# A change to a kernel

A Trainium2 kernel in Tile. Each change is traced through the code before it is run; then its result is given, and at the end why.

## The inputs

From the reference program:

~~~python
kernel_name = 'mk_recurrent_d2_jaxref_r8_3048f7'
~~~

The reference program's inputs, by name, type and shape:

~~~text
L0_attn_x: float32 [16, 512, 128]
L0_attn_w_in: float32 [256, 128]
L0_attn_b_in: float32 [256]
L0_attn_w_a: float32 [128, 1, 32]
L0_attn_b_a: float32 [128]
L0_attn_w_b: float32 [128, 1, 32]
L0_attn_b_b: float32 [128]
L0_attn_w_out: float32 [128, 256]
L0_attn_b_out: float32 [128]
L0_ffn_wqkv: float32 [2, 128, 1536]
L0_ffn_q_scale: float32 [2, 64]
L0_ffn_k_scale: float32 [2, 64]
L0_ffn_wo: float32 [2, 512, 128]
L0_ffn_ln_g: float32 [2, 128]
L0_ffn_ln_b: float32 [2, 128]
L0_ffn_w1: float32 [2, 128, 682]
L0_ffn_b1: float32 [2, 682]
L0_ffn_w2: float32 [2, 341, 128]
L0_ffn_b2: float32 [2, 128]
L1_attn_Wq: float32 [128, 128]
L1_attn_bq: float32 [128]
L1_attn_Wk: float32 [128, 128]
L1_attn_bk: float32 [128]
L1_attn_Wv: float32 [128, 128]
L1_attn_bv: float32 [128]
L1_attn_Wo: float32 [128, 128]
L1_attn_bo: float32 [128]
L1_ffn_gamma_x: float32 [128]
L1_ffn_gamma_slot: float32 [128]
L1_ffn_slot_embeds: float32 [8, 64, 128]
L1_ffn_w1: float32 [128, 512]
L1_ffn_w2: float32 [512, 128]
~~~

## The kernel

This version passes the check below. Parts that the changes do not touch are left out, as marked.

~~~python
from contextlib import ExitStack
from functools import partial
import numpy as np
import concourse.bass as bass
import concourse.tile as tile
from concourse import mybir
from concourse.masks import make_identity
F32 = mybir.dt.float32
F32R = mybir.dt.float32r
AF = mybir.ActivationFunctionType
ALU = mybir.AluOpType
AX = mybir.AxisListType
PSUM = bass.MemoryType.PSUM
DRAM = bass.MemoryType.DRAM
T = 512
D = 128
NW = 6
WS = 96
HID = 341
CH = [(0, 128), (128, 128), (256, 85)]
BIG = 1.0e30
ISQ8 = 1.0 / float(np.sqrt(8.0))
SQ128 = float(np.sqrt(128.0))
NBUF = {
    "pr0": 1, "q0": 4, "B0": 2, "hT0": 2, "wq0": 2, "rt0": 2, "kT0": 2, "qT0": 2, "y0": 2, "lg0": 1, "wc0": 1, "o0": 1, "pt0": 1, "xi0": 3, "st0": 1,
    "sa": 4, "qka": 2,
    "sd": 6, "ond": 1,
    "sb": 2, "Db": 1, "gmb": 2, "xrb": 2, "xTb": 1, "prb": 1,
}
NPSUM = {"pq": 1, "sc": 1, "x": 1, "y": 1, "a": 1, "s1": 1, "s2": 1, "pv": 1}
TAGS = {"pq0": "pq", "pq1": "pq", "sc0": "sc", "sc1": "sc", "tr0": "x", "tr1": "y", "aA": "a", "aS1": "a", "aS2": "a", "aM": "a", "s1": "s1", "s2": "s2", "pv": "pv"}
TAIL = {
    ("aA", 2): ["tr0"], ("aA", 1): ["tr0"], ("aM", 2): ["tr1"], ("aM", 1): ["tr1"],
    ("s1", 1): ["s1", "pq0"], ("s2", 1): ["s2", "sc0"], ("s2", 2): ["s2", "sc0"],
}
TLS = True
CONV = 1.8
CONV0 = -0.2
TOT = {"C": 204.0, "P": 11.0, "L0": 93.0, "A": 24.0, "S1": 57.0, "S2": 52.6, "M": 33.0}
PLAN = [['L0', 0.0, 0.98], ['L0b', 1.4137, 0.98], ['A', 2.6025, 0.5], ['S1', 3.27875, 0.9696], ['S2', 3.73, 0.98], ['M', 3.2785282551938075, 0.95]]
def tables():
    f = np.float32
    half = np.arange(0, 64, 2, dtype=f)
    inv = f(1.0) / f(10000.0) ** (half / f(64))
    t = np.arange(T, dtype=f)
    fr = t[:, None] * inv[None, :]
    base = (half + f(0.4 * 64)) / f(1.4 * 64)
    power = (t - f(T // 2)) / f(32.0)
    sc = base[None, :] ** power[:, None]
    cos, sin = np.cos(fr), np.sin(fr)
    rot = np.stack(
        [
            np.concatenate([cos * sc, cos * sc], 1),
            np.concatenate([-sin * sc, sin * sc], 1),
            np.concatenate([cos / sc, cos / sc], 1),
            np.concatenate([-sin / sc, sin / sc], 1),
        ]
    ).astype(f)
    theta = f(10000.0) ** (-np.arange(0, 8, 2, dtype=f) / f(8))
    fr = t[:, None] * theta[None, :]
    rm = np.concatenate([np.cos(fr), np.sin(fr)], 1).astype(f)
    c, s = rm[:, ::2], rm[:, 1::2]
    rope = np.stack(
        [
            np.concatenate([c, s], 1),
            np.concatenate([-s, c], 1),
            np.concatenate([-c, -s], 1),
            np.concatenate([s, -c], 1),
        ]
    ).astype(f)
    tau = np.arange(64)[:, None]
    kap = np.arange(128)[None, :]
    ok = (kap >= tau) & (kap <= tau + 64)
    m = np.where(ok, 0.0, -BIG).astype(f)
    m0 = np.where(ok & (kap >= 64), 0.0, -BIG).astype(f)
    mask = np.zeros((128, 2, 128), f)
    col = np.ones((128, 1), f)
    col[85] = 0.0625
    for p in range(2):
        mask[:64, p] = m0 if p == 0 else m
        mask[64:, p] = m
    rot = np.ascontiguousarray(rot.reshape(4, 4, 128, 64).transpose(2, 0, 1, 3)).reshape(128, 1024)
    return rot, rope, mask.reshape(128, 256), col
def bc_row(ap, parts):
    return ap.rearrange("(o d) -> o d", o=1).to_broadcast([parts, ap.shape[0]])
def body(ctx, tc, a):
    nc = tc.nc
    NB = a["x"].shape[0]
    V, S, G, PE = nc.vector, nc.scalar, nc.gpsimd, nc.tensor
    dma = nc.sync.dma_start
    bcp = NW * NB
    const = ctx.enter_context(tc.tile_pool(name="const", bufs=1))
    dram = ctx.enter_context(tc.tile_pool(name="dram", bufs=1, space=DRAM))
    psb = ctx.enter_context(tc.tile_pool(name="psB", bufs=1, space=PSUM))
    def pst(par, nm):
        g = TAGS[("s1", "s2", "aA", "pv")[par]]
        return psb.tile([128, 512], F32, tag=g, name=nm, bufs=NPSUM[g])
    def behind(later, earlier):
        tc.add_manual_dep(
            later.ins, earlier.ins.name, mybir.DependencyInfo(mybir.DependencyClass.NoSync, mybir.DependencyReason.DATA),
            reason="one group",
        )
    def tied(steps):
        after = None
        for step in steps:
            if after is None:
                after = step()
                continue
            with tc.high_priority():
                mm = step()
            behind(mm, after)
            after = mm
    s0d = dram.tile([NB, T, D], F32, name="s0d")
    xnd = dram.tile([NB, 128, 512], F32, name="xnd")
    xnTd = dram.tile([NB, 128, 512], F32, name="xnTd")
    part = dram.tile([WS // 4, bcp, 512], F32, name="part")
    step = const.tile([128, 256], F32, name="step")
    G.memset(step, 0.0)
    ident = step[:, 1:129]
    make_identity(nc, ident)
    mhalf = const.tile([128, 16], F32, name="mhalf")
    G.memset(mhalf, -0.5)
    def layer_stats(pool, src, par, nm):
        st = pool.tile([128, 4, 6], F32, tag=f"st{par}", name=f"st{nm}")
        mv = pool.tile([128, 4, 2], F32, tag=f"mv{par}", name=f"mv{nm}")
        for p in range(4):
            V.bn_stats(st[:, p, :], src[:, p, :])
            V.bn_aggr(mv[:, p, :], st[:, p, :])
        return mv, inverse(pool, mv, par, nm)
    def inverse(pool, mv, par, nm):
        ve = pool.tile([128, 4], F32, tag=f"ve{par}", name=f"ve{nm}")
        V.tensor_scalar(ve, mv[:, :, 1], 1e-5, None, ALU.add)
        rs = pool.tile([128, 4], F32, tag=f"rs{par}", name=f"rs{nm}")
        G.tensor_tensor(rs, ve, mhalf[:, 0:4], ALU.pow)
        return rs
    def normalise(dst, src, mv, rs):
        for p in range(4):
            V.tensor_scalar(dst[:, p, :], src[:, p, :], mv[:, p, 0:1], rs[:, p : p + 1], ALU.subtract, ALU.mult)
    def transpose4(dst, src, par, nm, eng):
        pt = pst(par, nm)
        for p in range(4):
            PE.transpose(pt[:, p * 128 : p * 128 + 128], src(p), ident)
        eng(dst, pt)
    wo = const.tile([128, 2, 4, 128], F32, name="wo")
    w1h = const.tile([128, 2, 2 * HID], F32R, name="w1h")
    w1l = const.tile([128, 2, 2 * HID], F32R, name="w1l")
    w2 = const.tile([128, 2, 3, 128], F32, name="w2")
    b1 = const.tile([128, 2, 2, 3], F32, name="b1")
    rot = const.tile([128, 2, 2, 4, 2, 64], F32, name="rot")
    maskf = const.tile([128, 2, 128], F32, name="maskf")
    wqd = dram.tile([2, 4, 128, 2, 384], F32R, name="wqd")
    wk0 = ctx.enter_context(tc.tile_pool(name="wk0", bufs=2))
    vbuf = []
    for l in range(2):
        vb = []
        for i in range(2):
            v = wk0.tile([128, 4, 2, 65], F32, name=f"vbuf{l}{i}", bufs=1)
            vs = wk0.tile([128, 4, 2, 65], F32, name=f"vsbuf{l}{i}", bufs=1)
            for t in (v, vs):
                G.memset(t[:, :, :, 64:65], 1.0)
            G.memset(vs[0:64, 0], 0.0)
            vb.append((v, vs))
        vbuf.append(vb)
    qks, Vts, ops, turned = {}, [], [], [0]
    mxd = dram.tile([2, 4, 2, 2, 8, 128], F32R, name="mxd")
    scq = dram.tile([2, 512, 512], F32R, name="scq")
    sck = dram.tile([2, 512, 512], F32R, name="sck")
    x1d = dram.tile([4, T, D], F32, name="x1d")
    pools = {"0": wk0}
    cnt = [0, 0]
    def mk(sid, b, dflt):
        def tl(shape, tag, dt=F32):
            cnt[0] += 1
            tg = f"{tag}{sid}"
            return pools[sid].tile(shape, dt, tag=tg, name=f"{tag}{sid}_{b}_{cnt[0]}", bufs=NBUF.get(tg, 2))
        def pt_(nm, tag=dflt):
            cnt[0] += 1
            alt = TAIL.get((tag, NB - b))
            if alt:
                tag = alt[cnt[1] % len(alt)]
                cnt[1] += 1
            return psb.tile([128, 512], F32, tag=TAGS[tag], name=f"{nm}{sid}_{b}_{cnt[0]}", bufs=NPSUM[TAGS[tag]])
        def quad(src, nm, tag=dflt):
            pt = pt_(nm, tag)
            for p in range(4):
                PE.transpose(pt[:, p * 128 : p * 128 + 128], src(p), ident)
            return pt
        def split(pt, tag):
            t = tl([128, 2, 512], tag, F32R)
            S.copy(t[:, 0, :], pt)
            V.tensor_tensor(t[:, 1, :], pt, t[:, 0, :].bitcast(F32), ALU.subtract)
            return t
        return tl, pt_, quad, split
    def mm3(out, lh, ll, rh, rl, start=True, stop=True):
        PE.matmul(out, lh, rh, start=start, stop=False)
        PE.matmul(out, lh, rl, start=False, stop=False)
        PE.matmul(out, ll, rh, start=False, stop=stop)
    def setup():
        tl, pt_, quad, split = mk("0", 0, "tr0")
        lg = tl([128, 4], "lg")
        dma(out=lg, in_=a["lgb"])
        dma(out=b1.rearrange("p l k j -> p (l k j)"), in_=a["b1p"])
        wcol = tl([128, 1], "wc")
        dma(out=wcol, in_=a["wcol"])
        dma(out=maskf.rearrange("p i k -> p (i k)"), in_=a["mask"])
        qkb = tl([128, 2, 2, 64], "q")
        dma(out=qkb.rearrange("p l i d -> p (l i d)"), in_=bc_row(a["qks"], 128))
        V.tensor_scalar(qkb[:, :, 0, :], qkb[:, :, 0, :], 8.0, None, ALU.mult)
        rt = tl([128, 4, 4, 64], "rt")
        dma(out=rt.rearrange("p i n d -> p (i n d)"), in_=a["rot"])
        yield 1
        for l in range(2):
# ... lines 213 to 230 left out
            dma(out=wo[:, l], in_=a["wo"][l].rearrange("(c p) d -> p c d", p=128))
            w1 = tl([128, 2 * HID], "rt")
            dma(out=w1, in_=a["w1"][l])
            dma(out=w2[:, l].rearrange("p j d -> p (j d)"), in_=a["w2p"][l])
            V.tensor_scalar(w2[:, l, 2, :], w2[:, l, 2, :], wcol, None, ALU.mult)
            for k in range(2):
                for j, (r, n) in enumerate(CH):
                    pb = pt_("pb")
                    PE.matmul(pb[:n, 0:1], w1[:, k * HID + r : k * HID + r + n], lg[:, 2 * l + 1 : 2 * l + 2], start=True, stop=True)
                    V.tensor_tensor(b1[:n, l, k, j : j + 1], b1[:n, l, k, j : j + 1], pb[:n, 0:1], ALU.add)
            V.tensor_scalar(w1, w1, lg[:, 2 * l : 2 * l + 1], None, ALU.mult)
            V.tensor_copy(w1h[:, l, :], w1)
            V.tensor_tensor(w1l[:, l, :], w1, w1h[:, l, :].bitcast(F32), ALU.subtract)
            yield 1
    def load_x(tl, b, tag):
        x = tl([128, 4, 128], tag)
        dma(out=x, in_=a["x"][b].rearrange("(n p) d -> p n d", p=128))
        return x
    def layer(b, l, box):
        tl, pt_, quad, split = mk("0", b, f"tr{l}")
        if l == 0:
            xf = tl([128, 4, 128], "xi")
            dma(out=xf, in_=xnd[b].rearrange("t (p d) -> t p d", p=4))
            box[b] = xf
        xf = box[b]
        def shift(src):
            h = pt_("hS")
            PE.matmul(h[:, 0:256], step[:, 0:128], src[:, :, 64:128], start=True, stop=False)
            PE.matmul(h[:, 64:256], step[:, 128:256], src[:, 0:3, 64:128], start=False, stop=True)
            return h[:, 0:256].rearrange("t (p d) -> t p d", p=4)
# ... lines 261 to 266 left out
        else:
            hs = pt_("hT")
            PE.matmul(hs[64:128, 0:1], ident[0:64, 64:128], ident[0:64, 0:1], start=True, stop=True)
            for p in range(4):
                n = 128 if p < 3 else 127
                PE.transpose(hs[0:64, p * 128 : p * 128 + 128], xf[:, p, 0:64], ident)
                PE.matmul(hs[64:128, p * 128 + 1 : p * 128 + 1 + n], xf[:n, p, 64:128], ident[:n, :n], start=True, stop=True)
        hT = split(hs, "hT")
        oT = tl([128, 4, 512], "B")
        yield 2
        def proj(c):
            wq = tl([128, 2, 384], "wq", F32R)
            G.dma_start(out=wq, in_=wqd[l, c])
            ss = tl([128, 4, 4], "ss")
            rt = tl([128, 4, 4, 64], "rt")
            v, vs = vbuf[l][c % 2]
            for p2 in range(0, 4, 2):
                qk = tl([128, 2, 256], "q")
                for i in range(2):
                    p = p2 + i
                    pq = pt_("pq", f"pq{l}")
                    cs = slice(p * 128, p * 128 + 128)
                    mm3(pq[:, 0:384], hT[:, 0, cs], hT[:, 1, cs], wq[:, 0, :], wq[:, 1, :])
                    S.copy(qk[:, i, :], pq[:, 0:256])
                    S.copy(v[:, p, :, 0:64], pq[:, 256:384].rearrange("t (h d) -> t h d", h=2))
                    yield 1.3
                ps = slice(p2, p2 + 2)
                V.tensor_tensor(
                    rt[:, ps].rearrange("t p (i h) d -> t p i h d", i=2), qk.rearrange("t p (i h d) -> t p i h d", i=2, h=2),
                    rot[:, l, 0, ps, :, None, :].to_broadcast([128, 2, 2, 2, 64]), ALU.mult,
                )
                t2 = tl([128, 2, 2, 2, 2, 32], "q")
                V.tensor_tensor(
                    t2, qk.rearrange("t p (i h s d) -> t p i h s d", i=2, h=2, s=2)[:, :, :, :, ::-1, :],
                    rot[:, l, 1, ps].rearrange("t p i (s d) -> t p i s d", s=2)[:, :, :, None, :, :].to_broadcast([128, 2, 2, 2, 2, 32]), ALU.mult,
                )
                sq = tl([128, 8, 64], "q")
                S.activation(sq, qk.rearrange("t p (g d) -> t (p g) d", d=64), AF.Square)
                V.tensor_reduce(ss[:, ps, :].rearrange("t p g -> t (p g)"), sq, AX.X, ALU.add)
                rf = rt[:, ps].rearrange("t p g d -> t (p g d)")
                G.tensor_tensor(rf, rf, t2.rearrange("t p i h s d -> t (p i h s d)"), ALU.add)
            dma(out=vs[0:64, 1:4], in_=v[64:128, 0:3])
            dma(out=vs[64:128], in_=v[0:64])
            ssf = ss.rearrange("t p g -> t (p g)")
            V.tensor_scalar(ssf, ssf, 1e-24, None, ALU.max)
            y = tl([128, 4, 4], "y")
            G.tensor_tensor(y.rearrange("t p g -> t (p g)"), ssf, mhalf, ALU.pow)
            G.tensor_tensor(rt, rt, y[:, :, :, None].to_broadcast([128, 4, 4, 64]), ALU.mult)
            yield 0.5
            pj[c] = (rt, v, vs)
        def turn(c):
            rt, v, vs = pj.pop(c)
            qT = tl([128, 512], "qT")
            S.copy(qT, quad(lambda p: rt[:, p, 0:2, :].rearrange("t g d -> t (g d)"), "qT"))
            yield 1
            kT = tl([128, 512], "kT")
            S.copy(kT, quad(lambda p: rt[:, p, 2:4, :].rearrange("t g d -> t (g d)"), "kT"))
            yield 1
            pj[c] = (qT, kT, v, vs)
        def attend(c):
            qT, kT, v, vs = pj.pop(c)
            o = tl([128, 4, 2, 64], "o")
            scs = [pt_("sc", f"sc{l}"), pt_("sd", f"tr{l}")]
            s4 = [t.rearrange("t (p k) -> t p k", p=4) for t in scs]
            def score(u, hh):
                r0, q0, k0 = 64 * hh, 64 * (u % 2), 64 * max(u - 1, 0)
                return PE.matmul(
                    s4[hh][q0 : q0 + 64, u // 2, :],
                    qT[r0 : r0 + 64, 64 * u : 64 * u + 64],
                    kT[r0 : r0 + 64, k0 : k0 + 128] if u else kT[r0 : r0 + 64, None, 0:64].to_broadcast([64, 2, 64]),
                    start=True, stop=True,
                )
            tied([partial(score, 2 * p + i, hh) for p in range(4) for hh in range(2) for i in range(2)])
            yield 2.4
            pr = tl([128, 2, 4, 128], "pr")
            m = tl([128, 2, 4], "m")
            for hh in (1, 0):
                for p in range(4):
                    V.tensor_tensor_reduce(
                        pr[:, hh, p, :], s4[hh][:, p, :], maskf[:, min(p, 1), :], -1.0, BIG, ALU.add, ALU.min, m[:, hh, p : p + 1],
                    )
                for p in range(4):
                    S.activation(pr[:, hh, p, :], pr[:, hh, p, :], AF.Exp, bias=m[:, hh, p : p + 1], scale=-1.0)
                yield 1.5
            for hh in (1, 0):
                prT = tl([128, 512], "pt")
                S.copy(prT, quad(lambda p: pr[:, hh, p, :], "prT"))
                yield 0.6
                po3 = pt_("po")[:, 0:260].rearrange("t (p d) -> t p d", p=4)
                tied([
                    partial(
                        PE.matmul, po3[64 * (u % 2) : 64 * (u % 2) + 64, u // 2, :], prT[:, 64 * u : 64 * u + 64],
                        (v if u % 2 else vs)[:, u // 2, hh, :], start=True, stop=True,
                    )
                    for u in range(8)
                ])
                ri = tl([128, 4], "ri")
                V.reciprocal(ri, po3[:, :, 64])
                V.tensor_tensor(o[:, :, hh, :], po3[:, :, 0:64], ri[:, :, None].to_broadcast([128, 4, 64]), ALU.mult)
                yield 1
            po = quad(lambda p: o[:, p].rearrange("t h d -> t (h d)"), "oT")
            S.copy(oT[:, c, :], po)
            yield 0.8
        pj = {}
# ... lines 371 to 373 left out
            if c < 3:
                yield from proj(c + 1)
            yield from attend(c)
        pw = pt_("pw")
        for p in range(4):
            for c in range(4):
                PE.matmul(pw[:, p * 128 : p * 128 + 128], oT[:, c, p * 128 : p * 128 + 128], wo[:, l, c, :], start=(c == 0), stop=(c == 3))
        V.tensor_tensor(xf, xf, pw.rearrange("t (p d) -> t p d", p=4), ALU.add)
        yield 4
        h = shift(xf)
        yield 3
        st = tl([128, 4, 2, 6], "st")
        mv = tl([128, 4, 2], "mv")
        for p in range(4):
# ... lines 388 to 395 left out
        yield 3
        hnT = split(quad(lambda p: hn[:, p, :], "hnT"), "hT")
        hh = tl([128, 3, 512], "B")
        G.memset(hh[64:128, 2, :], 16.0)
        yield 2
        for j, (r, n) in enumerate(CH):
            pg = pt_("pg")
            cs = slice(HID + r, HID + r + n)
            mm3(pg[:n], w1h[:, l, cs], w1l[:, l, cs], hnT[:, 0, :], hnT[:, 1, :])
            V.tensor_scalar(hh[:n, j, :], pg[:n], b1[:n, l, 1, j : j + 1], None, ALU.add)
            yield 0.8
        S.activation(hh, hh, AF.Gelu)
        for j, (r, n) in enumerate(CH):
            pa = pt_("pa")
            cs = slice(r, r + n)
            mm3(pa[:n], w1h[:, l, cs], w1l[:, l, cs], hnT[:, 0, :], hnT[:, 1, :])
            V.scalar_tensor_tensor(hh[:n, j, :], pa[:n], b1[:n, l, 0, j : j + 1], hh[:n, j, :], ALU.add, ALU.mult)
            yield 0.8
        pw = pt_("pw2")
        for p in range(4):
            for j, (r, n) in enumerate(CH):
                n1 = 86 if j == 2 else n
                PE.matmul(pw[:, p * 128 : p * 128 + 128], hh[:n1, j, p * 128 : p * 128 + 128], w2[:n1, l, j, :], start=(j == 0), stop=(j == 2))
        V.tensor_tensor(xf, xf, pw.rearrange("t (p d) -> t p d", p=4), ALU.add)
        yield 3
    def pre(b):
        g0 = box.pop(b)
        tl, pt_, quad, split = mk("a", b, "aA")
        x = load_x(tl, b, "s")
        s0 = tl([128, 4, 128], "s")
        dma(out=s0, in_=s0d[b].rearrange("(n p) d -> p n d", p=128))
        th = tl([128, 4, 128], "s")
        S.activation(th, g0, AF.Tanh, scale=0.5)
        V.scalar_tensor_tensor(th, th, 1.0, g0, ALU.add, ALU.mult)
        G.tensor_tensor(th, th, s0, ALU.mult)
        x1 = tl([128, 4, 128], "s")
        V.scalar_tensor_tensor(x1, th, 0.5, x, ALU.mult, ALU.add)
        dma(out=x1d[b % 4].rearrange("(n p) d -> p n d", p=128), in_=x1)
# ... lines 434 to 454 left out
        Vt = Vts[b % 2]
        for p in range(4):
# ... lines 457 to 467 left out
            t1f = t1.rearrange("t h a i -> t (h a i)")
            t2f = t2.rearrange("t h a i -> t (h a i)")
            for i in range(2):
                G.tensor_tensor(qk[i][:, p, :], t1f[:, 128 * i : 128 * i + 128], t2f[:, 128 * i : 128 * i + 128], ALU.add)
            G.tensor_tensor(
                Vt[:, p, 0:144].rearrange("t (h r) -> t h r", r=9)[:, :, 0:8], t1f[:, 256:384].rearrange("t (h i) -> t h i", i=8),
                t2f[:, 256:384].rearrange("t (h i) -> t h i", i=8), ALU.add,
            )
            yield 2
        sc_ = (
            scq[b % 2].rearrange("(a j r s) t -> s j a r t", a=8, s=2, j=4),
            sck[b % 2].rearrange("(a j r s) t -> s j a r t", a=8, s=2, j=4),
        )
        for i in range(2):
            pq = quad(lambda p: qk[i][:, p, :], "pqk")
            hi = tl([128, 512], "s", F32R)
            S.copy(hi, pq)
            lo = tl([128, 512], "s", F32R)
            V.tensor_tensor(lo, pq, hi.bitcast(F32), ALU.subtract)
            for j, t in enumerate((hi, lo, hi) if i else (hi, hi, lo)):
                for k_ in range(2):
                    dma(out=sc_[i][k_, j].bitcast(F32), in_=t[64 * k_ : 64 * k_ + 64].bitcast(F32))
            yield 3
    def first(b):
        tl, pt_, quad, split = mk("c", b, "aS1")
        for G_ in range(4):
            n = 4 * b + G_
            assert turned[0] > n - len(ops)
            QS, KS = ops[n % len(ops)]
            qsrc = scq[b % 2, 128 * G_ : 128 * G_ + 128]
            ksrc = sck[b % 2, 128 * G_ : 128 * G_ + 128]
            for i in range(2):
                G.dma_start(out=QS[64 * i : 64 * i + 64, i, :], in_=qsrc[64 * i : 64 * i + 64])
                G.dma_start(out=KS[i:128:2, i, :], in_=ksrc[i:128:2])
            mx = tl([128, 4, 4], "mx")
            yield 2
            for qt in range(4):
                for g in range(4):
                    sc = pt_("s1", "s1")
                    PE.matmul(sc, QS[:, g // 2, qt * 128 : qt * 128 + 128], KS[:, g % 2, :], start=True, stop=True)
                    V.tensor_reduce(mx[:, g, qt : qt + 1], sc, AX.X, ALU.max)
                    yield 0.7
            pm = pt_("pm")
            PE.transpose(pm[:16, 0:128], mx.rearrange("t g q -> t (g q)"), ident)
            mm = mk("d", b, "aS1")[0]([16, 2, 128], "s", F32R)
            S.activation(mm[:, 0, :], pm[:16, 0:128], AF.Copy, scale=-1.0)
            V.scalar_tensor_tensor(mm[:, 1, :], pm[:16, 0:128], -1.0, mm[:, 0, :].bitcast(F32), ALU.mult, ALU.subtract)
            dst = mxd[b % 2, G_]
            for i in range(2):
                dma(out=dst[i].rearrange("j n t -> n j t").bitcast(F32), in_=mm[8 * i : 8 * i + 8].bitcast(F32))
            for i in range(2):
                G.dma_start(out=QS[64 * i + 48 : 64 * i + 52, i, :], in_=dst[i].rearrange("j (g q) t -> (j g) (q t)", g=2))
            qks[b, G_] = (QS, KS)
            yield 1
    def second(b):
        tl, pt_, quad, split = mk("d", b, "aS2")
        on = tl([128, 4, 2, 4, 2, 8], "on")
        Vt = Vts[b % 2]
        for G_ in range(4):
            QS, KS = qks.pop((b, G_))
            pv = pt_("pv", "pv")
            for kt in range(4):
                es = []
                for g in range(4):
                    sc = pt_("s2", "s2")
                    PE.matmul(sc, KS[:, g % 2, kt * 128 : kt * 128 + 128], QS[:, g // 2, :], start=True, stop=True)
                    e = tl([128, 512], "s")
                    S.activation(e, sc, AF.Exp, scale=ISQ8)
                    es.append(e)
                    yield 0.6
                group = []
                for g in (3, 0, 1, 2):
                    hd = 8 * (g % 2) + 2 * G_ + g // 2
                    q = 2 * (g % 2) + g // 2
                    group.append(partial(
                        PE.matmul, pv[32 * q : 32 * q + 32, :], Vt[:, kt, 9 * hd : 9 * hd + 32], es[g], start=(kt == 0), stop=(kt == 3),
                    ))
                tied(group)
            turned[0] = 4 * b + G_ + 1
            ou = tl([128, 512], "s")
            S.copy(ou, pv)
            yield 0.5
            pu4 = quad(lambda p: ou[:, p * 128 : p * 128 + 128], "pu").rearrange("t (p g r) -> t p g r", p=4, g=4)
            ri = tl([128, 4, 4], "ri1")
            V.reciprocal(ri, pu4[:, :, :, 8])
            V.tensor_tensor(
                on[:, :, :, G_].rearrange("t p s h r -> t p s (h r)"), pu4[:, :, :, 0:8],
                ri[:, :, :, None].to_broadcast([128, 4, 4, 8]), ALU.mult,
            )
            yield 0.8
        x1 = tl([128, 4, 128], "s")
        dma(out=x1, in_=x1d[b % 4].rearrange("(n p) d -> p n d", p=128))
        o5 = on.rearrange("t p s a h (i e) -> t p (s a h) i e", e=2)
        t1 = tl([128, 4, 16, 2, 4], "s")
        t2 = tl([128, 4, 16, 2, 4], "s")
        for k_, t in ((0, t1), (1, t2)):
            for hf in range(2):
                G.tensor_tensor(
                    t[:, :, :, hf, :], o5[:, :, :, :, k_],
                    rope[:, 2 + k_, :, None, 4 * hf : 4 * hf + 4].to_broadcast([128, 4, 16, 4]), ALU.mult,
                )
        ao = tl([128, 4, 128], "s")
        G.tensor_tensor(ao.rearrange("t p c -> t (p c)"), t1.rearrange("t p h a i -> t (p h a i)"), t2.rearrange("t p h a i -> t (p h a i)"), ALU.add)
        yield 3
        aoT = tl([128, 512], "s")
        S.copy(aoT, quad(lambda p: ao[:, p, :], "aoT"))
        pw = pt_("pwo")
        for p in range(4):
            PE.matmul(pw[:, p * 128 : p * 128 + 128], aoT[:, p * 128 : p * 128 + 128], wol1, start=True, stop=True)
        s1 = tl([128, 4, 128], "s")
        V.tensor_tensor(s1, pw.rearrange("t (p d) -> t p d", p=4), bol1[:, None, :].to_broadcast([128, 4, 128]), ALU.add)
        yield 2
        gm, rc = prs.pop(b)
        G.tensor_tensor(s1, s1, gm, ALU.mult)
        for p in range(4):
            V.scalar_tensor_tensor(x1[:, p, :], s1[:, p, :], rc[:, p : p + 1], x1[:, p, :], ALU.mult, ALU.add)
        yield 2
        dma(out=a["out"][b].rearrange("(n p) d -> p n d", p=128), in_=x1)
        yield 0
    def moe(b, xrs, prs):
        xr = xrs.pop(b)
        tl, pt_, quad, split = mk("b", b, "aM")
# ... lines 590 to 592 left out
        for k_ in range(4):
# ... lines 594 to 606 left out
        for s2 in range(2):
# ... lines 608 to 637 left out
        for p in range(4):
# ... lines 639 to 653 left out
            th = gm[:, p, :]
            S.activation(th, pu[:, 0:128], AF.Tanh, scale=rc[:, p : p + 1])
            V.scalar_tensor_tensor(th, th, 1.0, pu[:, 0:128], ALU.add, ALU.mult)
            yield 1
        prs[b] = (gm, rc)
        yield 2
    def conv():
        with ExitStack() as st:
            big = st.enter_context(tc.tile_pool(name="big", bufs=1))
            wk = st.enter_context(tc.tile_pool(name="wk", bufs=2))
            winT = big.tile([128, 256], F32, name="winT")
            dma(out=winT, in_=a["w_inT"])
            binb = big.tile([128, 2, 128], F32, name="binb")
            for k in range(2):
                dma(out=binb[:, :, 64 * k : 64 * k + 64], in_=bc_row(a["b_in"], 128).rearrange("p (k c j) -> p k c j", k=2, c=2)[:, k])
            bab = big.tile([bcp, 2, 128], F32, name="bab")
            dma(out=bab[:, 0, :], in_=bc_row(a["b_a"], bcp))
            dma(out=bab[:, 1, :], in_=bc_row(a["b_b"], bcp))
            woutT = big.tile([128, 2, 128], F32, name="woutT")
# ... lines 673 to 675 left out
            boutb = big.tile([bcp, 128], F32, name="boutb")
            dma(out=boutb, in_=bc_row(a["b_out"], bcp))
            Z = big.tile([128, 128, WS], F32, name="Z")
            xnTs = []
            for i in range(2):
                t = big.tile([128, 32 + T + 64], F32, name=f"xnTp{i}")
                V.memset(t, 0.0)
                xnTs.append(t)
            for ck in range(2):
                wc = winT.rearrange("p (k c j) -> p c k j", k=2, c=2)[:, ck]
                for b in range(NB):
                    xnT = xnTs[b % 2]
                    if ck == 0:
                        xt = wk.tile([128, 4, 128], F32, tag="xA", name=f"xA{b}")
# ... lines 690 to 713 left out
                for g in range(13):
                    c0 = 5 * g
                    n = min(5, 64 - c0)
                    tp = wk.tile([128, 2, 5, WS], F32, tag="toep", name=f"toep{ck}_{g}")
                    res = []
                    for k, nm in enumerate(("wpad_a", "wpad_b")):
# ... lines 720 to 725 left out
                        cv = wk.tile([bcp, 5, WS], F32, tag=f"cv{k}", name=f"cv{ck}_{g}_{k}", bufs=1)
# ... lines 727 to 732 left out
                        th = wk.tile([bcp, 5, WS], F32, tag=f"th{k}", name=f"th{ck}_{g}_{k}", bufs=1)
# ... lines 734 to 741 left out
                for q in range(WS // 4):
# ... lines 743 to 746 left out
                    yt = wk.tile([128, 4, bcp], F32, tag="yt", name=f"yt{ck}_{q}")
                    S.copy(yt, ptv)
                    so = wk.tile([bcp, 512], F32, tag="so", name=f"so{ck}_{q}")
# ... lines 750 to 769 left out
    def late():
        nonlocal rope, wl1, bl1, wol1, bol1, wf1, wf2, seh, sel
        const2 = ctx.enter_context(tc.tile_pool(name="const2", bufs=1))
        pers = ctx.enter_context(tc.tile_pool(name="pers", bufs=1))
        for i in range(2):
            Vt = pers.tile([128, 4, 168], F32, name=f"Vt{i}")
            G.memset(Vt, 1.0)
            Vts.append(Vt)
        for i in range(3):
            QS = pers.tile([128, 2, 512], F32R, name=f"QS{i}")
            KS = pers.tile([128, 2, 512], F32R, name=f"KS{i}")
            for t in (QS, KS):
                G.memset(t.bitcast(F32), 0.0)
            ops.append((QS, KS))
        wk1 = ctx.enter_context(tc.tile_pool(name="wk1", bufs=2))
        for k in "abcd":
            pools[k] = wk1
        def tmp(shape, nm):
            return wk1.tile(shape, F32, tag="sa", name=nm, bufs=NBUF["sa"])
        ow = tmp([128, 512], "ow")
        V.memset(ow, 1.0)
        zw = tmp([128, 512], "zw")
        V.memset(zw, 0.0)
        for i in range(2):
            q5 = scq[i].rearrange("(a j r s) t -> s j a r t", a=8, s=2, j=4)
            k5 = sck[i].rearrange("(a j r s) t -> s j a r t", a=8, s=2, j=4)
            for k in range(2):
                dma(out=q5[k, 3].bitcast(F32), in_=zw[0:64])
                dma(out=k5[k, 3, :, 2:8].bitcast(F32), in_=zw[0:48])
                dma(out=k5[k, 3, :, 0:2].bitcast(F32), in_=ow[0:16])
        rope = const2.tile([128, 4, 4, 8], F32, name="rope")
        wl1 = const2.tile([128, 384], F32, name="wl1")
        bl1 = const2.tile([128, 384], F32, name="bl1")
        wol1 = const2.tile([128, 128], F32, name="wol1")
        bol1 = const2.tile([128, 128], F32, name="bol1")
        wf1 = const2.tile([128, 512], F32, name="wf1")
        wf2 = const2.tile([128, 4, 128], F32, name="wf2")
        seh = const2.tile([128, 512], F32R, name="seh")
        sel = const2.tile([128, 512], F32R, name="sel")
        for i in range(4):
            dma(out=rope[:, i], in_=a["rope"][i].rearrange("(n p) d -> p n d", p=128))
        for i, nm in enumerate("qkv"):
            dma(out=wl1[:, i * 128 : i * 128 + 128], in_=a[f"W{nm}T"])
            dma(out=bl1[:, i * 128 : i * 128 + 128], in_=bc_row(a[f"b{nm}"], 128))
        dma(out=wol1, in_=a["WoT"])
        dma(out=bol1, in_=bc_row(a["bo"], 128))
        dma(out=wf1, in_=a["wf1"])
        dma(out=wf2, in_=a["wf2"].rearrange("(j p) d -> p j d", p=128))
        gx = const2.tile([128, 2], F32, name="gx")
        dma(out=gx[:, 0:1], in_=a["gamma_x"].rearrange("(p o) -> p o", o=1))
        dma(out=gx[:, 1:2], in_=a["gamma_slot"].rearrange("(p o) -> p o", o=1))
        V.tensor_scalar(wf1, wf1, gx[:, 0:1], None, ALU.mult)
        gg = const2.tile([128, 1], F32, name="gg")
        V.tensor_tensor(gg, gx[:, 0:1], gx[:, 1:2], ALU.mult)
        se = tmp([128, 4, 128], "se")
        dma(out=se, in_=a["slots"].rearrange("(n p) d -> p n d", p=128))
        sq = tmp([128, 4, 128], "sesq")
        ss = const2.tile([128, 4], F32, name="sess")
        for p in range(4):
            S.activation(sq[:, p, :], se[:, p, :], AF.Square, accum_out=ss[:, p : p + 1])
        V.tensor_scalar(ss, ss, 1e-24, None, ALU.max)
        sr = const2.tile([128, 4], F32, name="sesr")
        G.tensor_tensor(sr, ss, mhalf[:, 0:4], ALU.pow)
        V.tensor_scalar(sr, sr, SQ128, None, ALU.mult)
        for p in range(4):
            V.tensor_scalar(se[:, p, :], se[:, p, :], sr[:, p : p + 1], None, ALU.mult)
        seT = tmp([128, 512], "seT")
        transpose4(seT, lambda p: se[:, p, :], 0, "pse", lambda d, s: V.tensor_scalar(d, s, gg, None, ALU.mult))
        V.tensor_copy(seh, seT)
        V.tensor_tensor(sel, seT, seh.bitcast(F32), ALU.subtract)
    rope = wl1 = bl1 = wol1 = bol1 = wf1 = wf2 = seh = sel = None
    import heapq
    box, xrs, prs = {}, {}, {}
    make = {
        "L0": lambda b: layer(b, 0, box), "L0b": lambda b: layer(b, 1, box), "A": pre, "S1": first, "S2": second,
        "M": lambda b: moe(b, xrs, prs),
        "C": lambda b: conv(), "P": lambda b: setup(),
    }
    tot = dict(TOT, L0b=TOT["L0"])
# ... lines 849 to 854 left out
        t, k, b, nm, ln, gen = heapq.heappop(heap)
# ... lines 856 to 871 left out
    def wpad(n):
        w = np.asarray(inputs[n])
        return np.pad(w.reshape(w.shape[0], w.shape[2]), ((0, 0), (96, 96)))
# ... lines 875 to 909 left out
def program(arrays):
    import concourse.bacc as bacc
    nc = bacc.Bacc("TRN2", target_bir_lowering=False, num_devices=1)
    a = {}
    named = {}
    for k, v in arrays.items():
        named[f"in_{k}_dram"] = v
        a[k] = nc.dram_tensor(f"in_{k}_dram", v.shape, mybir.dt.from_np(v.dtype), kind="ExternalInput").ap()
    a["out"] = nc.dram_tensor("out_0_dram", arrays["x"].shape, F32, kind="ExternalOutput").ap()
    with tile.TileContext(nc, schedule_with_timeline_sim=TLS) as tc, ExitStack() as ctx:
        body(ctx, tc, a)
    return nc, named
def kernel(**inputs):
    from concourse.bass_utils import run_bass_kernel_spmd
    nc, named = program(arrays_of(inputs))
    r = run_bass_kernel_spmd(nc, [named], core_ids=[0])
    return r.results[0]["out_0_dram"]
~~~

## The check

Each version is built for the chip and then run in the instruction-level simulator with its race detector on. The run must end, and the outputs must be finite and agree with the reference within bounds. A version can fail by a data race, a semaphore race, a deadlock, NaN or inf, wrong values, a read of memory that it has not written, or a refusal by the build. The simulator fills memory that was never written with NaN and refuses most reads of bytes that still belong to an earlier tile. Tile gives a tile its slot at its first write; tiles of one tag take their slots in the order in which the code first writes them, while other ready work may be reordered; a deadlock over slots is found when the kernel is built. The race detector takes semaphore waits and drains, with what follows from them, as order. Queue order serves between TensorE's matmuls and transposes, except in the row-tile case below; on another engine it does not order a compute instruction's write after an earlier compute instruction's read, whatever the distance. It also counts as data races, when nothing orders them, two engines on one PSUM bank and 32-partition quadrant, reads included; two matmuls from different row tiles of one tiling mode into one bank and quadrant; and two Pool instructions in which different Q7 cores both read or both write the same 16 partitions, the cores being counted from each operand's start partition. A wait on an engine's compute instruction covers its earlier compute instructions. Most reads of SBUF or PSUM bytes last written under another tensor's name are refused, padding included.

## Change 1, to the kernel above

~~~diff
--- before.py
+++ after.py
@@ -23,21 +23,19 @@
 SQ128 = float(np.sqrt(128.0))
 NBUF = {
     "pr0": 1, "q0": 4, "B0": 2, "hT0": 2, "wq0": 2, "rt0": 2, "kT0": 2, "qT0": 2, "y0": 2, "lg0": 1, "wc0": 1, "o0": 1, "pt0": 1, "xi0": 3, "st0": 1,
-    "sa": 4, "qka": 2,
-    "sd": 6, "ond": 1,
+    "w10": 1, "sa": 4, "qka": 2, "QSc": 2, "KSc": 2, "mmc": 1,
+    "esd": 4, "sd": 2, "ond": 1,
     "sb": 2, "Db": 1, "gmb": 2, "xrb": 2, "xTb": 1, "prb": 1,
 }
-NPSUM = {"pq": 1, "sc": 1, "x": 1, "y": 1, "a": 1, "s1": 1, "s2": 1, "pv": 1}
-TAGS = {"pq0": "pq", "pq1": "pq", "sc0": "sc", "sc1": "sc", "tr0": "x", "tr1": "y", "aA": "a", "aS1": "a", "aS2": "a", "aM": "a", "s1": "s1", "s2": "s2", "pv": "pv"}
+TAGS = {"pq0": "pq", "pq1": "pq", "sc0": "z", "sc1": "z", "tr0": "x", "tr1": "y", "aA": "z", "aS1": "z", "aS2": "z", "aM": "z"}
 TAIL = {
     ("aA", 2): ["tr0"], ("aA", 1): ["tr0"], ("aM", 2): ["tr1"], ("aM", 1): ["tr1"],
-    ("s1", 1): ["s1", "pq0"], ("s2", 1): ["s2", "sc0"], ("s2", 2): ["s2", "sc0"],
 }
 TLS = True
 CONV = 1.8
 CONV0 = -0.2
 TOT = {"C": 204.0, "P": 11.0, "L0": 93.0, "A": 24.0, "S1": 57.0, "S2": 52.6, "M": 33.0}
-PLAN = [['L0', 0.0, 0.98], ['L0b', 1.4137, 0.98], ['A', 2.6025, 0.5], ['S1', 3.27875, 0.9696], ['S2', 3.73, 0.98], ['M', 3.2785282551938075, 0.95]]
+PLAN = [['L0', 0.0, 0.98], ['L0b', 1.4137, 0.98], ['A', 2.6025, 0.5], ['S1', 3.27875, 0.9696], ['S2', 3.55, 0.98], ['M', 3.2785282551938075, 0.95]]
 def tables():
     f = np.float32
     half = np.arange(0, 64, 2, dtype=f)
@@ -92,9 +90,9 @@
     const = ctx.enter_context(tc.tile_pool(name="const", bufs=1))
     dram = ctx.enter_context(tc.tile_pool(name="dram", bufs=1, space=DRAM))
     psb = ctx.enter_context(tc.tile_pool(name="psB", bufs=1, space=PSUM))
+    pools = {}
     def pst(par, nm):
-        g = TAGS[("s1", "s2", "aA", "pv")[par]]
-        return psb.tile([128, 512], F32, tag=g, name=nm, bufs=NPSUM[g])
+        return pools["conv"].tile([128, 512], F32, tag=f"v{par}", name=nm, bufs=1)
     def behind(later, earlier):
         tc.add_manual_dep(
             later.ins, earlier.ins.name, mybir.DependencyInfo(mybir.DependencyClass.NoSync, mybir.DependencyReason.DATA),
@@ -136,37 +134,28 @@
     def normalise(dst, src, mv, rs):
         for p in range(4):
             V.tensor_scalar(dst[:, p, :], src[:, p, :], mv[:, p, 0:1], rs[:, p : p + 1], ALU.subtract, ALU.mult)
-    def transpose4(dst, src, par, nm, eng):
-        pt = pst(par, nm)
-        for p in range(4):
-            PE.transpose(pt[:, p * 128 : p * 128 + 128], src(p), ident)
-        eng(dst, pt)
     wo = const.tile([128, 2, 4, 128], F32, name="wo")
-    w1h = const.tile([128, 2, 2 * HID], F32R, name="w1h")
-    w1l = const.tile([128, 2, 2 * HID], F32R, name="w1l")
     w2 = const.tile([128, 2, 3, 128], F32, name="w2")
     b1 = const.tile([128, 2, 2, 3], F32, name="b1")
     rot = const.tile([128, 2, 2, 4, 2, 64], F32, name="rot")
     maskf = const.tile([128, 2, 128], F32, name="maskf")
     wqd = dram.tile([2, 4, 128, 2, 384], F32R, name="wqd")
+    w1d = dram.tile([2, 128, 2, 2 * HID], F32R, name="w1d")
     wk0 = ctx.enter_context(tc.tile_pool(name="wk0", bufs=2))
     vbuf = []
     for l in range(2):
-        vb = []
-        for i in range(2):
-            v = wk0.tile([128, 4, 2, 65], F32, name=f"vbuf{l}{i}", bufs=1)
-            vs = wk0.tile([128, 4, 2, 65], F32, name=f"vsbuf{l}{i}", bufs=1)
-            for t in (v, vs):
-                G.memset(t[:, :, :, 64:65], 1.0)
-            G.memset(vs[0:64, 0], 0.0)
-            vb.append((v, vs))
-        vbuf.append(vb)
-    qks, Vts, ops, turned = {}, [], [], [0]
-    mxd = dram.tile([2, 4, 2, 2, 8, 128], F32R, name="mxd")
+        vs = wk0.tile([128, 4, 2, 65], F32, name=f"vsbuf{l}", bufs=1)
+        vb = [wk0.tile([128, 4, 2, 65], F32, name=f"vbuf{l}{i}", bufs=1) for i in range(2)]
+        for t in (*vb, vs):
+            G.memset(t[:, :, :, 64:65], 1.0)
+        G.memset(vs[0:64, 0], 0.0)
+        vbuf.append((vb, vs))
+    qks, Vts, turned = {}, [], [0]
+    mxd = dram.tile([2, 4, 2, 2048], F32R, name="mxd")
     scq = dram.tile([2, 512, 512], F32R, name="scq")
     sck = dram.tile([2, 512, 512], F32R, name="sck")
     x1d = dram.tile([4, T, D], F32, name="x1d")
-    pools = {"0": wk0}
+    pools["0"] = wk0
     cnt = [0, 0]
     def mk(sid, b, dflt):
         def tl(shape, tag, dt=F32):
@@ -179,7 +168,7 @@
             if alt:
                 tag = alt[cnt[1] % len(alt)]
                 cnt[1] += 1
-            return psb.tile([128, 512], F32, tag=TAGS[tag], name=f"{nm}{sid}_{b}_{cnt[0]}", bufs=NPSUM[TAGS[tag]])
+            return psb.tile([128, 512], F32, tag=TAGS[tag], name=f"{nm}{sid}_{b}_{cnt[0]}", bufs=1)
         def quad(src, nm, tag=dflt):
             pt = pt_(nm, tag)
             for p in range(4):
@@ -191,6 +180,9 @@
             V.tensor_tensor(t[:, 1, :], pt, t[:, 0, :].bitcast(F32), ALU.subtract)
             return t
         return tl, pt_, quad, split
+    def four(nm):
+        cnt[0] += 1
+        return pools["four"].tile([128, 4, 512], F32, tag="four", name=f"{nm}_{cnt[0]}", bufs=1)
     def mm3(out, lh, ll, rh, rl, start=True, stop=True):
         PE.matmul(out, lh, rh, start=start, stop=False)
         PE.matmul(out, lh, rl, start=False, stop=False)
@@ -239,8 +231,10 @@
                     PE.matmul(pb[:n, 0:1], w1[:, k * HID + r : k * HID + r + n], lg[:, 2 * l + 1 : 2 * l + 2], start=True, stop=True)
                     V.tensor_tensor(b1[:n, l, k, j : j + 1], b1[:n, l, k, j : j + 1], pb[:n, 0:1], ALU.add)
             V.tensor_scalar(w1, w1, lg[:, 2 * l : 2 * l + 1], None, ALU.mult)
-            V.tensor_copy(w1h[:, l, :], w1)
-            V.tensor_tensor(w1l[:, l, :], w1, w1h[:, l, :].bitcast(F32), ALU.subtract)
+            ws = tl([128, 2, 2 * HID], "w1", F32R)
+            V.tensor_copy(ws[:, 0, :], w1)
+            V.tensor_tensor(ws[:, 1, :], w1, ws[:, 0, :].bitcast(F32), ALU.subtract)
+            dma(out=w1d[l].bitcast(F32), in_=ws.bitcast(F32))
             yield 1
     def load_x(tl, b, tag):
         x = tl([128, 4, 128], tag)
@@ -279,7 +273,7 @@
             G.dma_start(out=wq, in_=wqd[l, c])
             ss = tl([128, 4, 4], "ss")
             rt = tl([128, 4, 4, 64], "rt")
-            v, vs = vbuf[l][c % 2]
+            v, vs = vbuf[l][0][c % 2], vbuf[l][1]
             for p2 in range(0, 4, 2):
                 qk = tl([128, 2, 256], "q")
                 for i in range(2):
@@ -305,8 +299,6 @@
                 V.tensor_reduce(ss[:, ps, :].rearrange("t p g -> t (p g)"), sq, AX.X, ALU.add)
                 rf = rt[:, ps].rearrange("t p g d -> t (p g d)")
                 G.tensor_tensor(rf, rf, t2.rearrange("t p i h s d -> t (p i h s d)"), ALU.add)
-            dma(out=vs[0:64, 1:4], in_=v[64:128, 0:3])
-            dma(out=vs[64:128], in_=v[0:64])
             ssf = ss.rearrange("t p g -> t (p g)")
             V.tensor_scalar(ssf, ssf, 1e-24, None, ALU.max)
             y = tl([128, 4, 4], "y")
@@ -325,6 +317,8 @@
             pj[c] = (qT, kT, v, vs)
         def attend(c):
             qT, kT, v, vs = pj.pop(c)
+            dma(out=vs[0:64, 1:4], in_=v[64:128, 0:3])
+            dma(out=vs[64:128], in_=v[0:64])
             o = tl([128, 4, 2, 64], "o")
             scs = [pt_("sc", f"sc{l}"), pt_("sd", f"tr{l}")]
             s4 = [t.rearrange("t (p k) -> t p k", p=4) for t in scs]
@@ -374,6 +368,8 @@
             if c < 3:
                 yield from proj(c + 1)
             yield from attend(c)
+        w1 = tl([128, 2, 2 * HID], "w1", F32R)
+        dma(out=w1.bitcast(F32), in_=w1d[l].bitcast(F32))
         pw = pt_("pw")
         for p in range(4):
             for c in range(4):
@@ -401,14 +397,14 @@
         for j, (r, n) in enumerate(CH):
             pg = pt_("pg")
             cs = slice(HID + r, HID + r + n)
-            mm3(pg[:n], w1h[:, l, cs], w1l[:, l, cs], hnT[:, 0, :], hnT[:, 1, :])
+            mm3(pg[:n], w1[:, 0, cs], w1[:, 1, cs], hnT[:, 0, :], hnT[:, 1, :])
             V.tensor_scalar(hh[:n, j, :], pg[:n], b1[:n, l, 1, j : j + 1], None, ALU.add)
             yield 0.8
         S.activation(hh, hh, AF.Gelu)
         for j, (r, n) in enumerate(CH):
             pa = pt_("pa")
             cs = slice(r, r + n)
-            mm3(pa[:n], w1h[:, l, cs], w1l[:, l, cs], hnT[:, 0, :], hnT[:, 1, :])
+            mm3(pa[:n], w1[:, 0, cs], w1[:, 1, cs], hnT[:, 0, :], hnT[:, 1, :])
             V.scalar_tensor_tensor(hh[:n, j, :], pa[:n], b1[:n, l, 0, j : j + 1], hh[:n, j, :], ALU.add, ALU.mult)
             yield 0.8
         pw = pt_("pw2")
@@ -475,8 +471,8 @@
             )
             yield 2
         sc_ = (
-            scq[b % 2].rearrange("(a j r s) t -> s j a r t", a=8, s=2, j=4),
-            sck[b % 2].rearrange("(a j r s) t -> s j a r t", a=8, s=2, j=4),
+            scq[b % 2].rearrange("(a s j r) t -> s j a r t", a=8, s=2, j=4),
+            sck[b % 2].rearrange("(a s j r) t -> s j a r t", a=8, s=2, j=4),
         )
         for i in range(2):
             pq = quad(lambda p: qk[i][:, p, :], "pqk")
@@ -491,32 +487,35 @@
     def first(b):
         tl, pt_, quad, split = mk("c", b, "aS1")
         for G_ in range(4):
-            n = 4 * b + G_
-            assert turned[0] > n - len(ops)
-            QS, KS = ops[n % len(ops)]
-            qsrc = scq[b % 2, 128 * G_ : 128 * G_ + 128]
-            ksrc = sck[b % 2, 128 * G_ : 128 * G_ + 128]
-            for i in range(2):
-                G.dma_start(out=QS[64 * i : 64 * i + 64, i, :], in_=qsrc[64 * i : 64 * i + 64])
-                G.dma_start(out=KS[i:128:2, i, :], in_=ksrc[i:128:2])
+            while turned[0] < 4 * b + G_ + 1 - NBUF["QSc"]:
+                yield 0.1
+            QS = tl([128, 512], "QS", F32R)
+            KS = tl([128, 512], "KS", F32R)
+            for t, src in ((QS, scq), (KS, sck)):
+                G.dma_start(out=t, in_=src[b % 2, 128 * G_ : 128 * G_ + 128])
             mx = tl([128, 4, 4], "mx")
             yield 2
             for qt in range(4):
-                for g in range(4):
-                    sc = pt_("s1", "s1")
-                    PE.matmul(sc, QS[:, g // 2, qt * 128 : qt * 128 + 128], KS[:, g % 2, :], start=True, stop=True)
-                    V.tensor_reduce(mx[:, g, qt : qt + 1], sc, AX.X, ALU.max)
-                    yield 0.7
+                sc = four("s1")
+                tied([
+                    partial(
+                        PE.matmul, sc[:, g, :], QS[32 * g : 32 * g + 32, qt * 128 : qt * 128 + 128], KS[32 * g : 32 * g + 32, :],
+                        start=True, stop=True,
+                    )
+                    for g in range(4)
+                ])
+                for i in range(2):
+                    V.tensor_reduce(mx[:, 2 * i : 2 * i + 2, qt : qt + 1], sc[:, 2 * i : 2 * i + 2, :], AX.X, ALU.max)
+                yield 2.8
             pm = pt_("pm")
             PE.transpose(pm[:16, 0:128], mx.rearrange("t g q -> t (g q)"), ident)
-            mm = mk("d", b, "aS1")[0]([16, 2, 128], "s", F32R)
+            mm = tl([16, 2, 128], "mm", F32R)
             S.activation(mm[:, 0, :], pm[:16, 0:128], AF.Copy, scale=-1.0)
             V.scalar_tensor_tensor(mm[:, 1, :], pm[:16, 0:128], -1.0, mm[:, 0, :].bitcast(F32), ALU.mult, ALU.subtract)
             dst = mxd[b % 2, G_]
-            for i in range(2):
-                dma(out=dst[i].rearrange("j n t -> n j t").bitcast(F32), in_=mm[8 * i : 8 * i + 8].bitcast(F32))
-            for i in range(2):
-                G.dma_start(out=QS[64 * i + 48 : 64 * i + 52, i, :], in_=dst[i].rearrange("j (g q) t -> (j g) (q t)", g=2))
+            dma(out=dst.rearrange("j (n t) -> n j t", t=128).bitcast(F32), in_=mm.bitcast(F32))
+            for j in range(2):
+                G.dma_start(out=QS.rearrange("(g r) t -> r g t", r=32)[24 + j], in_=dst[j].rearrange("(g t) -> g t", g=4))
             qks[b, G_] = (QS, KS)
             yield 1
     def second(b):
@@ -524,25 +523,34 @@
         on = tl([128, 4, 2, 4, 2, 8], "on")
         Vt = Vts[b % 2]
         for G_ in range(4):
+            while (b, G_) not in qks:
+                yield 0.1
             QS, KS = qks.pop((b, G_))
-            pv = pt_("pv", "pv")
+            es = []
             for kt in range(4):
-                es = []
-                for g in range(4):
-                    sc = pt_("s2", "s2")
-                    PE.matmul(sc, KS[:, g % 2, kt * 128 : kt * 128 + 128], QS[:, g // 2, :], start=True, stop=True)
-                    e = tl([128, 512], "s")
-                    S.activation(e, sc, AF.Exp, scale=ISQ8)
-                    es.append(e)
-                    yield 0.6
-                group = []
+                sc = four("s2")
+                tied([
+                    partial(
+                        PE.matmul, sc[:, g, :], KS[32 * g : 32 * g + 32, kt * 128 : kt * 128 + 128], QS[32 * g : 32 * g + 32, :],
+                        start=True, stop=True,
+                    )
+                    for g in range(4)
+                ])
+                e = tl([128, 4, 512], "es")
+                for i in range(2):
+                    S.activation(e[:, 2 * i : 2 * i + 2, :], sc[:, 2 * i : 2 * i + 2, :], AF.Exp, scale=ISQ8)
+                es.append(e)
+                yield 2.4
+            pv = four("pv")[:, 0, :]
+            group = []
+            for kt in range(4):
                 for g in (3, 0, 1, 2):
                     hd = 8 * (g % 2) + 2 * G_ + g // 2
                     q = 2 * (g % 2) + g // 2
                     group.append(partial(
-                        PE.matmul, pv[32 * q : 32 * q + 32, :], Vt[:, kt, 9 * hd : 9 * hd + 32], es[g], start=(kt == 0), stop=(kt == 3),
+                        PE.matmul, pv[32 * q : 32 * q + 32, :], Vt[:, kt, 9 * hd : 9 * hd + 32], es[kt][:, g, :], start=(kt == 0), stop=(kt == 3),
                     ))
-                tied(group)
+            tied(group)
             turned[0] = 4 * b + G_ + 1
             ou = tl([128, 512], "s")
             S.copy(ou, pv)
@@ -555,26 +563,25 @@
                 ri[:, :, :, None].to_broadcast([128, 4, 4, 8]), ALU.mult,
             )
             yield 0.8
-        x1 = tl([128, 4, 128], "s")
+        own = tl([128, 4, 512], "es")
+        x1 = own[:, 3, :].rearrange("t (p d) -> t p d", p=4)
         dma(out=x1, in_=x1d[b % 4].rearrange("(n p) d -> p n d", p=128))
         o5 = on.rearrange("t p s a h (i e) -> t p (s a h) i e", e=2)
-        t1 = tl([128, 4, 16, 2, 4], "s")
-        t2 = tl([128, 4, 16, 2, 4], "s")
+        t1, t2 = (own[:, k_, :].rearrange("t (p h a i) -> t p h a i", p=4, h=16, a=2) for k_ in range(2))
         for k_, t in ((0, t1), (1, t2)):
             for hf in range(2):
                 G.tensor_tensor(
                     t[:, :, :, hf, :], o5[:, :, :, :, k_],
                     rope[:, 2 + k_, :, None, 4 * hf : 4 * hf + 4].to_broadcast([128, 4, 16, 4]), ALU.mult,
                 )
-        ao = tl([128, 4, 128], "s")
-        G.tensor_tensor(ao.rearrange("t p c -> t (p c)"), t1.rearrange("t p h a i -> t (p h a i)"), t2.rearrange("t p h a i -> t (p h a i)"), ALU.add)
+        ao, aoT = own[:, 0, :], own[:, 1, :]
+        G.tensor_tensor(ao, ao, own[:, 1, :], ALU.add)
         yield 3
-        aoT = tl([128, 512], "s")
-        S.copy(aoT, quad(lambda p: ao[:, p, :], "aoT"))
+        S.copy(aoT, quad(lambda p: ao[:, p * 128 : p * 128 + 128], "aoT"))
         pw = pt_("pwo")
         for p in range(4):
             PE.matmul(pw[:, p * 128 : p * 128 + 128], aoT[:, p * 128 : p * 128 + 128], wol1, start=True, stop=True)
-        s1 = tl([128, 4, 128], "s")
+        s1 = own[:, 2, :].rearrange("t (p d) -> t p d", p=4)
         V.tensor_tensor(s1, pw.rearrange("t (p d) -> t p d", p=4), bol1[:, None, :].to_broadcast([128, 4, 128]), ALU.add)
         yield 2
         gm, rc = prs.pop(b)
@@ -660,6 +667,7 @@
     def conv():
         with ExitStack() as st:
             big = st.enter_context(tc.tile_pool(name="big", bufs=1))
+            pools["conv"] = st.enter_context(tc.tile_pool(name="psv", bufs=1, space=PSUM))
             wk = st.enter_context(tc.tile_pool(name="wk", bufs=2))
             winT = big.tile([128, 256], F32, name="winT")
             dma(out=winT, in_=a["w_inT"])
@@ -775,12 +783,7 @@
             Vt = pers.tile([128, 4, 168], F32, name=f"Vt{i}")
             G.memset(Vt, 1.0)
             Vts.append(Vt)
-        for i in range(3):
-            QS = pers.tile([128, 2, 512], F32R, name=f"QS{i}")
-            KS = pers.tile([128, 2, 512], F32R, name=f"KS{i}")
-            for t in (QS, KS):
-                G.memset(t.bitcast(F32), 0.0)
-            ops.append((QS, KS))
+        pools["four"] = ctx.enter_context(tc.tile_pool(name="psf", bufs=1, space=PSUM))
         wk1 = ctx.enter_context(tc.tile_pool(name="wk1", bufs=2))
         for k in "abcd":
             pools[k] = wk1
@@ -791,8 +794,8 @@
         zw = tmp([128, 512], "zw")
         V.memset(zw, 0.0)
         for i in range(2):
-            q5 = scq[i].rearrange("(a j r s) t -> s j a r t", a=8, s=2, j=4)
-            k5 = sck[i].rearrange("(a j r s) t -> s j a r t", a=8, s=2, j=4)
+            q5 = scq[i].rearrange("(a s j r) t -> s j a r t", a=8, s=2, j=4)
+            k5 = sck[i].rearrange("(a s j r) t -> s j a r t", a=8, s=2, j=4)
             for k in range(2):
                 dma(out=q5[k, 3].bitcast(F32), in_=zw[0:64])
                 dma(out=k5[k, 3, :, 2:8].bitcast(F32), in_=zw[0:48])
@@ -834,7 +837,10 @@
         for p in range(4):
             V.tensor_scalar(se[:, p, :], se[:, p, :], sr[:, p : p + 1], None, ALU.mult)
         seT = tmp([128, 512], "seT")
-        transpose4(seT, lambda p: se[:, p, :], 0, "pse", lambda d, s: V.tensor_scalar(d, s, gg, None, ALU.mult))
+        pse = four("pse")[:, 0, :]
+        for p in range(4):
+            PE.transpose(pse[:, p * 128 : p * 128 + 128], se[:, p, :], ident)
+        V.tensor_scalar(seT, pse, gg, None, ALU.mult)
         V.tensor_copy(seh, seT)
         V.tensor_tensor(sel, seT, seh.bitcast(F32), ALU.subtract)
     rope = wl1 = bl1 = wol1 = bol1 = wf1 = wf2 = seh = sel = None
~~~

### Trace

1. Hunks in order, no judgement.
- `NBUF` gains `w10` 1, `QSc`/`KSc` 2, `mmc` 1, `esd` 4; `sd` falls 6 to 2. `NPSUM` goes; PSUM tags become pq, z, x, y. S2 starts at 3.55.
- `pst` takes v{par} from a conv pool. `transpose4`, `w1h`, `w1l` go; DRAM `w1d` arrives.
- `vs` becomes one per layer. `mxd` becomes [2,4,2,2048]. `four` is [128,4,512] PSUM, one slot.
- `setup` stores split w1; `layer` reloads it. The `vs` DMAs move to `attend`.
- `scq`/`sck` rows become (a s j r). `first` uses K=32 row tiles; `second` holds four `es` tiles and reuses an `own` tile.
- `late` opens psf and drops the `ops` tiles.

2. PSUM capacity. psb has pq, z, x, y: 4 banks. psv has v0..v3: at most 4 banks. `four` is 4*512*4 = 8 KiB: 4 banks. conv and psf each make 8 with psb. They must not coexist: psv sits in conv's `with ExitStack()`. The lines that order `late` after conv are left out.

3. SBUF at the late phase, bytes per partition. Removed: w1h and w1l 2*5456 = 10912; two of four `vs`, 4160; six QS/KS, 24576; four sd slots, 8192. Total 47840. Added: w10 5456; QSc and KSc 8192; es 4*8192 = 32768; mmc 1024. Total 47440. The sum shrinks by 400. In the conv phase only the first two removals and w10 count, again a decrease.

4. Do the new rows match heads? Row = 64a + 32s + 8j + r. Group G_ takes 128 rows, a = 2G_ + a'. Row tile 32g gives a' = g//2, s = g%2. The stores put partitions 64*k_..+64, (a r), at s = k_, so head = 8s + a = 8*(g%2) + 2G_ + g//2, exactly `hd`. For g=3, G_=3 it is 8+6+1 = 15; `9*hd` = 135, and 135+32 = 167 stays within 168. `q5`/`k5` are rearranged alike: j=3 is rows 24..31, q zero, k one at r=0,1.

5. Does the maximum reach rows 24 and 25? mx transposes to n = 4g + qt, and `mm` is [16,2,128]. `dst.rearrange("j (n t) -> n j t", t=128)` is [16,2,128]. The read `dst[j]` as "(g t)", g=4, gives 512 per g, position 128*qt + t. `QS.rearrange("(g r) t -> r g t", r=32)[24 + j]` gives partitions 24+j, 56+j, 88+j, 120+j. After the index the leading dim is g, stepping 32 rows. The Trainium skill's DMA page takes partitions from dim 0 only, and here dim 0 alone steps them. KS rows 24, 25 hold ones, so hi and lo of -max are both added.

6. Row tiles in one bank? `sc[:, g, :]` is 512 fp32, one 2 KiB bank for each g. The PSUM page of the Trainium skill makes two row tiles in one bank and quadrant a collision; four row tiles meet four banks here. Operand starts 0, 32, 64, 96 are legal for K=32. QS and KS agree on partitions. Reuse of the slot waits for both reduces, or both activations, whose waits cover all four matmuls. The reduces read banks 0-1 and 2-3 after their writers. The output `mx[:, 2i:2i+2, qt:qt+1]` holds two elements per partition, as many as the reduction yields.

7. pv. `four("pv")[:, 0, :]` receives 16 matmuls, K=128, M=32, at partitions 32q. Four groups are open in one bank, but each owns a quadrant, and start clears bank times quadrant. The first trip kt=0 starts q=3,0,2,1 (for g=3,0,1,2); kt=3 ends each. All are full-row, so queue order serves. `S.copy(ou, pv)` follows.

8. QS/KS slots. `first` waits while `turned[0] < n - 1`. n=0 and 1: no wait. n=2 needs 1, set after the group that last reads QS 0. n=5 needs 4. So the earlier user's last read is in the code before reuse. Can the two generators starve each other? S1 spends 14.2 per group, about 0.242 of a period, so qks exist at 3.52, 3.76, 4.00, 4.25. S2 sets turned near 3.73, 3.94, 4.18, 4.43. S1 of n=4 starts near 4.28 with turned 3, as needed. S2 makes short waits only, and each yield returns 0.1.

9. es slots. Four e tiles are held until the pv group, and bufs is 4. Next batch: own is first written near 4.45, its last use near 4.58; e3 of the next batch comes near 4.68. The release of own thus precedes e3 in code, and own's path needs z and `prs` only. `four` tiles are always read before the next yield. No slot cycle arises.

10. z. `attend` holds z over yields 2.4 and 1.5, waiting for `pr0` (one slot). L0 and L0b have equal rates and delays, so z order and pr order agree. Layers need nothing from a, c or d users there, whose printed z reads follow their writes at once. A circle needs a layer resource held by those users; TAIL gives x or y to A and M late only, with local readers in the printed parts. Printed lines give no cycle; moe and pre are partly unseen.

11. own aliasing. t1 is slot 0, t2 slot 1, s1 slot 2, x1 slot 3. The add writes slot 0 from 0 and 1; the S.copy overwrites slot 1 after that add through the quad's dependence on ao. Every slice is written before it is read. Shapes 4*16*2*4 and 4*128 are both 512.

12. vs. proj(c+1) writes v[(c+1)%2] while attend(c) later DMAs from v[c%2]; attend(c-1) was the last reader of the other. For c=3 v[1] is read, after proj(3). vs is rewritten for c after the po matmuls of c-1 in code, and Tile supplies the wait. `vs[0:64, 0]` keeps zeros, column 64 included, as before; the copied rows carry v's ones.

13. w1. `ws` halves are written as F32R and stored by `dma(out=w1d[l].bitcast(F32), ...)`. The layer loads [128,2,682] with F32 on both sides, so HWDGE does no cast, the restriction the DMA page states. Bits arrive already rounded. The load fills the whole tile before pg reads it. One slot serves both layers: held about the last 0.2 of each, phases 0.41 apart. Whether the builder objects to an F32R operand delivered by an F32-typed DMA is unstated in the Trainium skill; wq and QS load as F32R instead. This stays an open risk.

14. Names. `transpose4`, `w1h`, `NPSUM`, `ops` have no printed user left; conv's hidden lines cannot be judged. prs(b) is ready near 4.17, before S2 pops it near 4.5. Vt and scq of b%2 are rewritten no earlier than about 4.60, after the last reads.

15. Weighing. No printed line gives a race, cycle or wrong index. The riskiest new access is the four row-tile matmuls into `sc[:, g, :]`, closed by one bank per g. The bitcast w1 load is the main residual doubt, a build refusal. The forecast is a pass.

Verdict before the run: it passes the check (chance of passing: 66 in 100).

### Result

The version passed the check.

## Why change 1 passed

A near version deadlocked:

~~~text
DeadlockException: Deadlock detected!
Tile QSc_0_1078_7378 (needed by I-7380, InstDMACopy from kernel.py::493) is waiting for a slot of tag 'QSc' of pool 'wk1' (bufs=2); all of that tag's slots are held by QSc_0_857_6409, QSc_0_956_6817.
Tile KSc_0_1079_7379 (needed by I-7381, InstDMACopy from kernel.py::493) is waiting for a slot of tag 'KSc' of pool 'wk1' (bufs=2); all of that tag's slots are held by KSc_0_858_6410, KSc_0_957_6818.
Tile xi0_5_1668_10084 (needed by I-10085, InstDMACopy from kernel.py::247) is waiting for a slot of tag 'xi0' of pool 'wk0' (bufs=3); all of that tag's slots are held by xi0_2_438_4470, xi0_3_767_5990, xi0_4_1192_7907.
[cut]
~~~

From that version to this one:

~~~diff
--- before.py
+++ after.py
@@ -36,5 +36,5 @@
 CONV0 = -0.2
 TOT = {"C": 204.0, "P": 11.0, "L0": 93.0, "A": 24.0, "S1": 57.0, "S2": 52.6, "M": 33.0}
-PLAN = [['L0', 0.0, 0.98], ['L0b', 1.4137, 0.98], ['A', 2.6025, 0.5], ['S1', 3.27875, 0.9696], ['S2', 3.73, 0.98], ['M', 3.2785282551938075, 0.95]]
+PLAN = [['L0', 0.0, 0.98], ['L0b', 1.4137, 0.98], ['A', 2.6025, 0.5], ['S1', 3.27875, 0.9696], ['S2', 3.55, 0.98], ['M', 3.2785282551938075, 0.95]]
 def tables():
     f = np.float32
@@ -151,5 +151,5 @@
         G.memset(vs[0:64, 0], 0.0)
         vbuf.append((vb, vs))
-    qks, Vts = {}, []
+    qks, Vts, turned = {}, [], [0]
     mxd = dram.tile([2, 4, 2, 2048], F32R, name="mxd")
     scq = dram.tile([2, 512, 512], F32R, name="scq")
@@ -488,4 +488,6 @@
         tl, pt_, quad, split = mk("c", b, "aS1")
         for G_ in range(4):
+            while turned[0] < 4 * b + G_ + 1 - NBUF["QSc"]:
+                yield 0.1
             QS = tl([128, 512], "QS", F32R)
             KS = tl([128, 512], "KS", F32R)
@@ -522,4 +524,6 @@
         Vt = Vts[b % 2]
         for G_ in range(4):
+            while (b, G_) not in qks:
+                yield 0.1
             QS, KS = qks.pop((b, G_))
             es = []
@@ -548,4 +552,5 @@
                     ))
             tied(group)
+            turned[0] = 4 * b + G_ + 1
             ou = tl([128, 512], "s")
             S.copy(ou, pv)
~~~

`first` now takes its third QS and KS only after the earliest pair's last readers have been traced. `while turned[0] < 4 * b + G_ + 1 - NBUF["QSc"]` holds n=2 until `turned[0]` is 1. `second` sets that after `tied(group)`, past every matmul that reads the pair. Conversely, `while (b, G_) not in qks` holds `second` until its operands exist.

The near version has neither loop, and S2 starts at 3.73. Scaled as in the trace, the third pair of `first` falls near 3.76, while the first group of `second` gets past its reads only near 3.86. The message fits: `QSc_0_1078_7378` waits while `QSc_0_857_6409` and `QSc_0_956_6817`, three allocations of b=0, hold both slots, and KSc does the same. The first write of the third pair thus stands in the code before the readers that free a slot. The rule comes from the stated check: tiles of a tag are first written in code order, and a slot cycle is found at build. The printed message does not show the remaining edges of the cycle; the `xi0` wait is likely a consequence. With S2 at 3.55, `turned[0]` becomes 1 near 3.73, before 3.76, so the earlier start satisfies this slot order on the timetable. Alone it would not do: without the loop in `second`, its third group would reach `qks.pop` near 3.96, before `first` stores that pair near 3.99. The loops enforce both orders. That separation is not run.

The row tiles also hold: `sc[:, g, :]` gives each its own bank, as the PSUM skill page requires.

On a chip. No chip run of this version is shown, and a pass in the simulator leaves that open.

The trace in hindsight. Step 8 decided it: it found the `turned` guard and tested n=2 and n=5 correctly. Its timetable is slightly false: "qks exist at 3.52, 3.76, 4.00, 4.25". `qks[b, G_]` is set before the last `yield 1`, at 13.2 of 14.2 units, so near 3.50, 3.75, 3.99, 4.23; "3.73, 3.94, 4.18, 4.43" then becomes 3.73, 3.93, 4.17, 4.41. Step 9 inherits the shift: `own` is first written near 4.43 and last used near 4.56, not 4.45 and 4.58. The order it concluded stays. These times assume the left-out driver scales yields by TOT and PLAN. Steps 2, 10 and 14 also leaned on left-out driver, moe, pre or conv lines. The pass settles for the build and simulator step 13's doubt about the F32-bitcast w1 load, step 10's unseen z users and step 2's PSUM lifetimes.

To carry over. When persistent operand buffers become pool tiles shared by interleaved generators, and the reader that frees a slot could stand behind the new first write, check that this reader is traced before that write, and, where start times alone do not keep that order, that a guard enforces it.
